# A change to a kernel

A Trainium2 kernel in raw Bass. Each change is traced through the code before it is run; then its result is given, and at the end why.

## The inputs

From the reference program:

~~~python
kernel_name = 'mk_vit_tower_cls_d1_tok_img1024_r4_bb9454'
~~~

The reference program's inputs, by name, type and shape:

~~~text
x: float32 [32, 3, 256, 256]
cls_tok: float32 [1, 1, 256]
L0_tok_scharr: float32 [2, 1, 3, 3]
L0_attn_w_qkv: float32 [256, 768]
L0_attn_b_qkv: float32 [768]
L0_attn_w_out: float32 [256, 256]
L0_attn_b_out: float32 [256]
L0_ffn_clip_x: float32 [1]
L0_ffn_clip_down: float32 [1]
L0_ffn_w_gate: float32 [704, 256]
L0_ffn_w_up: float32 [704, 256]
L0_ffn_w_down: float32 [256, 704]
~~~

## The kernel

This version passes the check below. Parts that the changes do not touch are left out, as marked.

~~~python
import concourse.bass as bass
from concourse import mybir
from contextlib import ExitStack
import numpy as np
B, CH, IMG, D = 32, 3, 256, 256
T = IMG + 1
H, HD = 16, 16
I = 704
P = 128
QT = IMG // P
KC = D // P
KT = 3
# ... lines 13 to 16 left out
QN = [IMG - q for q in Q0]
# ... lines 18 to 24 left out
GB, GR = 8, IMG // 8
# ... lines 26 to 33 left out
TB = 512
NB = B * IMG // TB
# ... lines 36 to 57 left out
def vit_tower(nc, x, cls_tok, scharr, w_qkv, b_qkv, w_out, b_out, clip_x, clip_down,
# ... lines 59 to 61 left out
    gray_dram = [nc.dram_tensor(f"gray_dram{i}", [IMG + 2, IMG + 2], fp32, kind="Internal").ap() for i in range(2)]
    ctx = ExitStack()
    with ctx:
        def sb(name, shape, dt=fp32):
            return ctx.enter_context(nc.sbuf_tensor(name, shape, dt))
        def sem(name):
            return ctx.enter_context(nc.semaphore(name))
        h2 = sb("h2", [P, B * QT, D])
        mean2 = sb("mean2", [P, B * QT])
        rstd2 = sb("rstd2", [P, B * QT])
        colmax = sb("colmax", [P, B * QT + 1])
# ... lines 73 to 76 left out
        one = sb("one", [P, P])
        crow = sb("crow", [1, D])
        cstat = sb("cstat", [1, 6 + 2])
        wgT, wuT = sb("wgT", [P, KC, I], bf16), sb("wuT", [P, KC, I], bf16)
# ... lines 81 to 88 left out
        def sb(name, shape, dt=fp32):
            return attention.enter_context(nc.sbuf_tensor(name, shape, dt))
        xin = [sb(f"xin{i}", [P, CH, QT, IMG]) for i in range(2)]
# ... lines 92 to 96 left out
        qx = kqr[:, 2 * KC * T:2 * KC * T + KC * IMG].rearrange("p (c t) -> p c t", c=KC)
        kpart = sb("kpart", [P, 3, KC, T], bf16)
        qpart = sb("qpart", [P, 3, KC, IMG], bf16)
# ... lines 100 to 112 left out
        gray = sb("gray", [P, QT, IMG])
        gst = sb("gst", [3 * GK, GB, IMG])
        habs = sb("habs", [P, QT, 2, IMG])
# ... lines 116 to 134 left out
        qr = sb("qr", [P, KC, IMG])
        kst = [sb(f"kst{i}", [SR + 2, H, T], bf16) for i in range(2)]
        qst = [sb(f"qst{i}", [SR + 2, H, IMG], bf16) for i in range(2)]
# ... lines 138 to 140 left out
        mpart = [sb(f"mpart{i}", [H, IMG], bf16) for i in range(2)]
        prob = sb("prob", [P, 2, 4, 512])
        yun = sb("yun", [P, 4, IMG])
        early = yun[:, 0, 0:C_END - C_MS]
        yn = sb("yn", [P, KC, IMG])
        den = sb("den", [P, H * IMG // P])
        rec = sb("rec", [H, IMG])
        sel = sb("sel", [P, 2 * P])
        def pb(name, shape):
            return attention.enter_context(nc.psum_tensor(name, shape, fp32))
        SX = pb("SX", [P, 2, 512])
        ST = pb("ST", [P, 2, 512])
# ... lines 153 to 188 left out
        max_done = sem("max_done")
# ... lines 190 to 208 left out
        def wait(eng, s, b, per, k):
            if isinstance(b, int):
                if 0 <= b < B:
# ... lines 212 to 214 left out
        def wait2(eng, s, b, par, per):
            if not isinstance(b, int):
                eng.wait_ge(s[par], (b - par) * (per // 2) + per)
            elif 0 <= b < B:
                eng.wait_ge(s[par], per * (b // 2 + 1))
        def valid(b):
            return not isinstance(b, int) or 0 <= b < B
        LAST = 6
        HEAD, TAIL = 8, B - 2
        def pipeline(eng, step, head=HEAD, tail=TAIL, end=B + LAST):
# ... lines 225 to 240 left out
        w_pe, w_copied = sem("w_pe"), sem("w_copied")
# ... lines 242 to 247 left out
        NW0, NW2 = 3, B + LAST - 2
        block = attention.enter_context(nc.Block())
        @block.sync
        def _(sp):
# ... lines 252 to 262 left out
            sp.dma_start(bv_row[:, :], b_qkv[2 * D:3 * D].rearrange("(o n) -> o n", o=1).broadcast_to([P, D])
                         ).then_inc(s_bias, 16)
            sp.dma_start(bo_row[:, :], b_out.rearrange("(o n) -> o n", o=1).broadcast_to([P, D])).then_inc(s_bias, 16)
# ... lines 266 to 268 left out
            GP = IMG + 2
            for g in gray_dram:
                for at, k in ((0, IMG + 1), (IMG * GP + IMG + 1, IMG + 3)):
                    sp.dma_start(bass.AP(g.tensor, at, [[GP * GP, 1], [1, k]]), zero[0:1, 0:k]).then_inc(s_zero, 16)
                sp.dma_start(bass.AP(g.tensor, IMG + 1, [[GP, P], [P * GP, QT], [1, 2]]),
# ... lines 274 to 278 left out
            def load_late():
# ... lines 280 to 287 left out
                for i in range(2):
                    sp.dma_start(vaug[i][KW - 1:KW, KT - 1, :, HD:HD + 1], one[0:1, 0:H],
                                 allow_slow_non_contiguous=True).then_inc(s_late, 16)
            def load_down():
                sp.wait_ge(gray_step, 2 * (B - 1))
                sp.dma_start(wraw[2][:, :, :], w_down.rearrange("(k p) i -> p k i", p=P)).then_inc(w_loaded[2], 16)
                for i, c in enumerate((clip_x, clip_down)):
                    sp.dma_start(clip[:, i:i + 1], c.rearrange("(o n) -> o n", o=1).broadcast_to([P, 1])
# ... lines 296 to 301 left out
            def step(n, par):
# ... lines 303 to 313 left out
                if valid(bW):
                    wait(sp, gray_step, bW, 2, 2)
                    wait(sp, gst_loaded, bC - 1, 96, 96)
                    for t in range(QT):
                        sp.dma_start(gray_dram[odd][1 + P * t:1 + P * t + P, 1:1 + IMG],
# ... lines 319 to 324 left out
                if valid(bW):
# ... lines 326 to 329 left out
                    for dx in range(3):
                        for row, k, at in ((0, GR, GR * dx), (GR, 2, 3 * GR + 2 * dx)):
                            src = bass.AP(gray_dram[odd].tensor, dx + row * (IMG + 2),
                                          [[IMG + 2, k], [GR * (IMG + 2), GB], [1, IMG]])
# ... lines 334 to 358 left out
                if isinstance(n, int) and n == B:
# ... lines 360 to 362 left out
        def _(pool):
# ... lines 364 to 371 left out
            fill(one[:, :], 1.0)
# ... lines 373 to 386 left out
            def select(b, g):
                if valid(b):
# ... lines 389 to 391 left out
                    p = prob[:, g % 2, :, 0:2 * IMG].rearrange("p j (k q) -> p j k q", k=2)[:, :, :, 0:P - 1]
                    nc.gpsimd.affine_select(p, p, [[0, 4], [-1, 2], [1, P - 1]], ALU.is_ge, 0.0, base=1,
                                            channel_multiplier=-1).then_inc(sel_done, 1)
            def step(n, par):
                bC, bP, bS, bT, bO = n - 2, n - 3, n - 4, n - 5, n - 6
                select(bT, 1)
                if valid(bS):
                    wait(pool, v_first, bS, 2, 1)
                    row = vcls[:, :].rearrange("p (h d) -> p h d", d=HD)
                    unit = one[0:1, 0:HD].rearrange("p (o d) -> p o d", o=1).broadcast_to([1, H, HD])
# ... lines 402 to 453 left out
        def _(act):
            for dx in range(3):
                tap = scharr[:, 0, :, dx].rearrange("(o f) y -> o f y", o=1)
                act.dma_start(taps[GR * dx:GR * dx + GR, :, :], tap.broadcast_to([GR, 2, 3]),
                              allow_slow_non_contiguous=True).then_inc(s_taps, 16)
                act.dma_start(taps[3 * GR + 2 * dx:3 * GR + 2 * dx + 2, :, :], tap.broadcast_to([2, 2, 3]),
# ... lines 460 to 466 left out
            def place_weights(tiles):
                for i in tiles:
                    w, k = TW[i]
                    act.wait_ge(w_pe, i + 1)
                    if w < 2:
                        dst = (wgT, wuT)[w][:, :, P * k:P * k + IW[k]]
                        src = SX[:, i % 2, 0:2 * P].rearrange("p (c i) -> p c i", c=KC)[:, :, 0:IW[k]]
                        nc.scalar.activation(dst, src, ACT.Copy, bias=-MAGIC).then_inc(w_copied, 1)
                    else:
                        src = (SX, ST)[k]
# ... lines 477 to 481 left out
            def step(n, par):
# ... lines 483 to 489 left out
                def exponential(b, u):
                    if valid(b):
# ... lines 492 to 498 left out
                        nc.scalar.activation(prob[:, g % 2, 2 * (u % 2):2 * (u % 2) + 2, 0:QEND],
                                             ST[:, :, 0:QEND], ACT.Exp).then_inc(exp_done, 1)
                def keys(m):
                    if valid(bP):
# ... lines 503 to 507 left out
                        nc.scalar.activation(kpart[:, 0, m, 1:T], M[m][:, 0:IMG], ACT.Identity, bias=bias
                                             ).then_inc(kx_ready, 1)
                        nc.scalar.activation(kx[:, m, 1:T], M[m][:, 0:IMG], ACT.Identity, bias=bias
                                             ).then_inc(kx_ready, 1)
                def queries(m):
                    if valid(bP):
# ... lines 514 to 517 left out
                        nc.scalar.activation(qpart[:, 0, m, :], M[0][:, 0:IMG], ACT.Identity,
                                             bias=bq4[:, m:m + 1], scale=HD ** -0.5).then_inc(qx_ready, 1)
                        nc.scalar.activation(qx[:, m, :], M[0][:, 0:IMG], ACT.Identity,
# ... lines 521 to 563 left out
                if valid(bC):
# ... lines 565 to 567 left out
                    nc.scalar.copy(xT[:, :, 0:1], xt[:, :, IMG - 1:IMG])
# ... lines 569 to 576 left out
                if isinstance(n, int) and n == B + 2:
                    act.wait_ge(clip_loaded, 16 * 2)
                    nc.scalar.activation(sg[:, :], clip[:, :], ACT.Exp, scale=-1.0).then_inc(sig_act, 1)
                if isinstance(n, int) and n == NW2:
# ... lines 581 to 583 left out
        def _(dve):
# ... lines 585 to 669 left out
            def class_largest():
# ... lines 671 to 674 left out
                nc.vector.tensor_reduce(colmax[0:1, B * QT:B * QT + 1], x2[0:1, 0, :], AX.X, ALU.max,
                                        apply_absolute_value=True).then_inc(s_cst, 1)
                dve.wait_ge(s_cst, 13)
            def maxima(b, u):
                if valid(b):
# ... lines 680 to 683 left out
                    nc.vector.tensor_reduce(mneg[:, 0, u // 4, 0, at], SX[:, :, S0:S0 + P + 1], AX.X, ALU.max,
                                            negate=True)
                    nc.vector.tensor_reduce(mneg[:, 1, u // 4, 0, at], SX[:, :, S1:S1 + T], AX.X, ALU.max,
                                            negate=True).then_inc(max_done, 1)
                    if u % 4 == 3:
                        m = mneg[:, :, u // 4, 0, :]
                        wait(dve, max_done, b, 8, u + 1)
# ... lines 691 to 694 left out
            def split(b, half_):
                if valid(b):
                    wait(dve, mT_done, b, 2, half_ + 1)
                    wait(dve, m_loaded[half_], b - 1, 16, 16)
                    nc.vector.tensor_copy(mpart[half_][:, :], M[1][0:H, 0:IMG]).then_inc(msplit, 1)
            bo2 = bo_row[:, :].rearrange("p (o d) -> p o d", o=1).broadcast_to([P, QT, D])
# ... lines 701 to 735 left out
                    wait(dve, rs2_done, b - 1, 1, 1)
                    nc.vector.tensor_scalar(ve2[:, :], ag2[:, :, 1], EPS, None, ALU.add).then_inc(ln2, 2)
            def step(n, par):
                bC, bP, bS, bT, bO = n - 2, n - 3, n - 4, n - 5, n - 6
                odd = 1 - par
                split(bT, 1)
                maxima(bS, 0)
                if valid(bO):
                    wait(dve, den_moved, bO, 64, 64)
                    nc.vector.reciprocal(den[:, :], den[:, :]).then_inc(rec_done, 1)
                maxima(bS, 1)
                maxima(bS, 2)
                edge_tile(bC, 0)
                if valid(bO):
                    wait(dve, rec_spread, bO, 1, 1)
                    wait(dve, y_moved, bO, 64, 64)
                    wait(dve, out_done, bO - 1, 1, 1)
                    nc.vector.tensor_tensor(yn[:, :, :], yun[:, 0:4:2, :],
                                            G[:, 1, :].rearrange("p (c t) -> p c t", c=KC), ALU.mult
                                            ).then_inc(yn_done, 1)
                maxima(bS, 3)
                edge_tile(bC, 1)
                split(bS, 0)
                edge_stats(bC)
                maxima(bS, 4)
                edge_kept(bC)
                if isinstance(n, int) and n == 2:
                    class_stats()
                    quantise(0, range(NW0, IT))
                if isinstance(n, int) and n == 3:
                    dve.wait_ge(s_init, N_INIT)
                    scales(1)
                    quantise(1, range(IT))
                maxima(bS, 5)
                if valid(bO):
                    wait(dve, out_done, bO, 1, 1)
                    nc.vector.tensor_tensor(h2[:, rows2(bO), :], h2[:, rows2(bO), :],
                                            M[0][:, :].rearrange("p (t d) -> p t d", t=QT), ALU.add
                                            ).then_inc(ln2, 1)
                maxima(bS, 6)
                resid_stats(bO)
                if valid(bP):
                    wait(dve, v_done, bP, 1, 1)
                    wait(dve, pv_done, bT, 4, 4)
                    va = vaug[odd]
                    wait2(dve, v_placed, bP - 1, par, 16)
                    nc.vector.tensor_tensor(vlast[:, :], M[1][0:1, 0:D], bv_row[0:1, :], ALU.add).then_inc(v_last, 1)
                    for k in range(QT):
                        nc.vector.tensor_tensor(va[:, k, :, 0:HD],
                                                M[1][:, D * k:D * k + D].rearrange("p (h d) -> p h d", d=HD),
                                                bv_row[:, :].rearrange("p (h d) -> p h d", d=HD), ALU.add
                                                ).then_inc(v_first, 1)
                maxima(bS, 7)
                if valid(bO):
                    wait(dve, rs2_done, bO, 1, 1)
                    for t in range(QT):
                        nc.vector.tensor_scalar(x2[:, t, :], h2[:, row_of(bO, t), :].rearrange("p o d -> p (o d)"),
                                                ag2[:, t, 0:1], rstd2[:, row_of(bO, t)],
                                                ALU.subtract, ALU.mult).then_inc(x2_step, 1)
                    wait(dve, x2_step, bO, XS, 2)
                    nc.vector.tensor_reduce(colmax[:, rows2(bO)], x2[:, :, :], AX.X, ALU.max,
                                            apply_absolute_value=True)
                    nc.vector.tensor_reduce(mean2[:, rows2(bO)], ag2[:, :, 0:1], AX.X, ALU.max).then_inc(x2_step, 2)
                if isinstance(n, int) and n == 3:
                    class_largest()
                if isinstance(n, int) and n == NW2:
                    scales(2)
                    quantise(2, range(KC))
                    dve.wait_ge(gray_step, 2 * B)
                    for k in range(KC):
                        go(nc.vector.tensor_scalar(sdiag[:, k, :], ident, wsc[2][:, k:k + 1], None, ALU.mult))
                    dve.wait_ge(sig_act, 1)
                    go(nc.vector.tensor_scalar(sg[:, :], sg[:, :], 1.0, None, ALU.add))
                    go(nc.vector.reciprocal(sg[:, :], sg[:, :]))
                    go(nc.vector.tensor_scalar(sg[:, :], sg[:, :], 1 / QMAX, None, ALU.mult))
                if isinstance(n, int) and n == B + LAST - 1:
                    dve.wait_ge(w_pe, len(TW) + 1)
                    nc.vector.tensor_copy(sd_row[:, :], SX[:, 1, D:2 * D]).then_inc(w_sd, 1)
            pipeline(dve, step)
        @block.tensor
# ... lines 816 to 821 stand in the diff
                last = mm(G[:, 0, c:c + 1], cls_hat[:, P * c:P * c + P], one[0:1, 0:1], start=True, stop=True)
            last.then_inc(s_cpe, 1)
            pe.wait_ge(s_cst, 5)
            for m in range(KC):
                for c in range(KC):
                    mm(G[:, 0, 4 + m:5 + m], wqkv[:, c, 2 * D + P * m:2 * D + P * m + P], xT[:, c, 0:1],
                       start=c == 0, stop=c == KC - 1)
            for m in range(KC):
                for c in range(KC):
                    mm(G[:, 0, 8 + m:9 + m], wqkv[:, c, D + P * m:D + P * m + P], xT[:, c, 0:1],
                       start=c == 0, stop=c == KC - 1)
# ... lines 833 to 838 stand in the diff
                last = mm(G[0:1, 1, 0:D], ccol[:, m:m + 1], wo[:, m, :], start=m == 0, stop=m == KC - 1)
            last.then_inc(s_cpe, 1)
            def turn(tiles):
                for i in tiles:
                    w, k = TW[i]
                    pe.wait_ge(w_step, w_ready(w, k))
                    if i >= 2:
                        pe.wait_ge(w_copied, i - 1)
                    if w < 2:
                        for c in range(KC):
                            last = nc.tensor.transpose(SX[:, i % 2, P * c:P * c + IW[k]],
                                                       wraw[w][0:IW[k], k, P * c:P * c + P], ident[0:IW[k], 0:IW[k]])
                    else:
                        if k == 0:
                            pe.wait_ge(w_copied, i)
                        for j in range(IT):
                            last = nc.tensor.transpose((SX, ST)[k][0:IW[j], j // 4, P * (j % 4):P * (j % 4) + P],
                                                       wraw[w][:, k, P * j:P * j + IW[j]], ident)
                    last.then_inc(w_pe, 1)
            def step(n, par):
                bC, bP, bS, bT, bO = n - 2, n - 3, n - 4, n - 5, n - 6
                odd = 1 - par
                ends = isinstance(n, int)
                def scores(u):
                    if valid(bS):
                        if u >= 1:
                            wait(pe, max_done, bS, 8, u)
                        else:
                            wait(pe, max_done, bS - 1, 8, 8)
                            wait2(pe, kst_loaded, bS, par, 96)
                            wait2(pe, qst_loaded, bS, par, 96)
                        for r in range(2):
                            for t, at, k in ((1, S1, T), (0, S0, P + 1)):
                                mm(SX[:, r, at:at + k], qst[par][0:SR, 2 * u + r, P * t:P * t + P],
                                   kst[par][0:SR, 2 * u + r, 0:k], start=t == 1, stop=False)
                            o = SX[:, r, S1 + P + 1:S1 + P + 1 + 2 * SD].rearrange("p (t k) -> p t k", t=2)[:, :, 0:P]
                            last = mm(o, ident_b[:, :], mask_s[:, :, :], start=False, stop=True)
                        last.then_inc(s_done, 1)
                def scores_t(b, par_, u):
                    if valid(b):
                        if u >= 1:
                            wait(pe, exp_done, b, 8, u)
                        else:
                            wait(pe, exp_done, b - 1, 8, 8)
                        if u % 4 == 0:
                            wait(pe, m_loaded[u // 4], b, 16, 16)
                        for r in range(2):
                            i = 2 * u + r
                            for k in range(KT):
                                last = mm(ST[0:KEYS[k], r, QAT[k]:QAT[k] + QN[k]],
                                          kst[par_][:, i, KFIRST[k]:KFIRST[k] + KEYS[k]], qst[par_][:, i, Q0[k]:IMG],
                                          start=True, stop=True)
                        last.then_inc(sT_done, 1)
                def outputs(b, par_, g):
                    if valid(b):
                        wait(pe, sel_done, b, 4, g + 1)
                        if g % 2 == 0:
                            wait(pe, yun_ready, b - 1, 2, g // 2 + 1)
                        if g == 2:
                            wait(pe, yn_done, b - 1, 1, 1)
                        if g == 0:
                            wait2(pe, v_placed, b, par_, 16)
                            wait(pe, v_ready, b, 1, 1)
                            wait(pe, v_first, b, 2, 2)
                        for k in range(KT):
                            for j in range(4):
                                o = G[32 * j:32 * j + 32, g // 2, IMG * (g % 2) + Q0[k]:IMG * (g % 2) + IMG]
                                last = mm(o, vaug[par_][0:KEYS[k], k, head_at(4 * g + j), :],
                                          prob[0:KEYS[k], g % 2, j, QAT[k]:QAT[k] + QN[k]],
                                          start=k == 0, stop=k == KT - 1)
                        last.then_inc(pv_done, 1)
                def edges(t):
                    if valid(bC):
                        if t == 0:
                            wait(pe, gst_loaded, bC, 96, 96)
                            wait(pe, msplit, bT, 2, 2)
                            if ends:
                                wait(pe, v_first, bS, 2, 2)
                                wait(pe, abs_done, bC - 1, 2, 2)
                        else:
                            wait(pe, kx_ready, bP, 4, 4)
                            if ends:
                                wait(pe, abs_done, bC, 2, 1)
                        for f in range(2):
                            for j in range(4):
                                last = mm(M[1][32 * j:32 * j + 32, IMG * f:IMG * f + IMG], cw[:, f, :],
                                          gst[:, 4 * t + j, :], start=True, stop=True)
                        last.then_inc(conv_done, 1)
                def keys(m):
                    if valid(bP):
                        if m == 0:
                            wait(pe, xT_ready, bP, 1, 1)
                        else:
                            wait(pe, abs_done, bC, 2, 1)
                            if ends:
                                wait(pe, msplit, bT, 2, 2)
                        for c in range(KC):
                            last = mm(M[m][:, 0:IMG], wqkv[:, c, D + P * m:D + P * m + P], xT[:, c, 1:T],
                                      start=c == 0, stop=c == KC - 1)
                        last.then_inc(k_done, 1)
                def queries(m):
                    if valid(bP):
                        if m == 0:
                            wait(pe, kx_ready, bP, 4, 2)
                        else:
                            wait(pe, qx_ready, bP, 4, 2)
                        for c in range(KC):
                            last = mm(M[0][:, 0:IMG], wqkv[:, c, P * m:P * m + P], xT[:, c, 1:T],
                                      start=c == 0, stop=c == KC - 1)
                        last.then_inc(q_done, 1)
                def values():
                    if valid(bP):
                        wait(pe, msplit, bS, 2, 1)
                        if ends:
                            wait(pe, abs_done, bC, 2, 2)
                        for k in range(QT):
                            for c in range(KC):
                                last = mm(M[1][:, D * k:D * k + D], xT[:, c, P * k:P * k + P], wqkv[:, c, 2 * D:3 * D],
                                          start=c == 0, stop=c == KC - 1)
                        last.then_inc(v_done, 1)
                def turn_max(half_):
                    if valid(bS):
                        wait(pe, m_low, bS, 2, half_ + 1)
                        if half_ == 0:
                            wait(pe, abs_done, bC, 2, 2)
                            if ends:
                                wait(pe, kx_ready, bP, 4, 4)
                                wait(pe, msplit, bT, 2, 2)
                        else:
                            wait(pe, v_first, bP, 2, 2)
                            if ends:
                                wait(pe, msplit, bS, 2, 1)
                        for t in range(QT):
                            last = nc.tensor.transpose(M[1][0:H, P * t:P * t + P],
                                                       mneg[:, t, half_, :, :].rearrange("p i h -> p (i h)"), ident)
                        last.then_inc(mT_done, 1)
                def spread_rec():
                    if valid(bO):
                        wait(pe, rec_moved, bO, 16, 16)
                        wait(pe, yun_ready, bO, 2, 2)
                        for c in range(KC):
                            last = mm(G[:, 1, IMG * c:IMG * c + IMG], sel[0:H, P * c:P * c + P],
                                      rec[:, :], start=True, stop=True)
                        last.then_inc(rec_spread, 1)
                def project(t):
                    if valid(bO):
                        if t == 0:
                            wait(pe, yn_done, bO, 1, 1)
                            wait(pe, qx_ready, bP, 4, 4)
                            if ends:
                                wait(pe, ln2, bO - 1, LN, 1)
                        for c in range(KC):
                            last = mm(M[0][:, D * t:D * t + D], yn[:, c, P * t:P * t + P], wop[:, c, :],
                                      start=c == 0, stop=c == KC - 1)
                        if t == QT - 1:
                            last.then_inc(out_done, 1)
                def transposes():
                    if valid(bC):
                        wait(pe, xhat_done, bC, 2, 2)
                        wait(pe, ln2, bO, LN, 1)
                        if ends:
                            wait(pe, qx_ready, bP, 4, 4)
                        for c in range(KC):
                            for t in range(QT):
                                last = nc.tensor.transpose(M[0][:, IMG * c + P * t:IMG * c + P * t + P],
                                                           xhat[:, t, P * c:P * c + P], ident)
                        last.then_inc(xT_done, 1)
                if ends and n == 4:
                    pe.wait_ge(w_copied, 2 * IT)
                    pe.wait_ge(s_init, N_INIT)
                    pe.wait_ge(s_late, 16 * N_LATE)
                    pe.wait_ge(s_cst, 8)
                    pe.wait_ge(s_prep, 11)
                scores(0)
                scores_t(bT, odd, 3)
# ... lines 1014 to 1019 stand in the diff
                scores(2)
                scores_t(bT, odd, 5)
                spread_rec()
                queries(0)
                edges(1)
                scores(3)
                scores_t(bT, odd, 6)
                outputs(bT, odd, 2)
                queries(1)
                turn_max(0)
                scores(4)
                scores_t(bT, odd, 7)
                project(0)
                project(1)
                scores(5)
                scores_t(bS, par, 0)
                outputs(bT, odd, 3)
                scores(6)
                scores_t(bS, par, 1)
                if ends and n == 3:
                    turn(range(0, IT))
                values()
                transposes()
                scores(7)
                scores_t(bS, par, 2)
                outputs(bS, par, 0)
# ... lines 1046 to 1053 stand in the diff
                    pe.wait_ge(w_copied, 2 * IT + 1)
# ... lines 1055 to 1060 stand in the diff
            return ctx.enter_context(nc.sbuf_tensor(name, shape, dt))
        h_dram = nc.dram_tensor("h_dram", [NB, P, IT, TB], fp32, kind="Internal").ap()
        TT = TB // P
        NR = NB - 6
        amx = sb("amx", [P, 2])
        gmx = sb("gmx", [1, 2])
        asc = sb("asc", [P, 2])
        ainv = sb("ainv", [P, 2])
        gsc, usc, hsc = sb("gsc", [P, IT]), sb("usc", [P, IT]), sb("hsc", [P, IT])
        nbias = mean2
        NC = B
        cst2 = sb("cst2", [NC, 2])
        pmax = sb("pmax", [P, NB + 1, IT])
        int8 = mybir.dt.int8
        oy = [sb(f"oy{i}", [P, TT, D]) for i in range(2)]
        xi = [o[:, 0, :].bitcast(int8).rearrange("p (t d) -> p t d", t=TT) for o in oy]
        xb = [o[:, 1:3, :].rearrange("p t d -> p (t d)").bitcast(bf16).rearrange("p (t d) -> p t d", t=TT) for o in oy]
        work = sb("work", [P, IT, TB])
        xqT = [work[:, i, :].bitcast(bf16).rearrange("p (c t) -> p c t", c=KC) for i in range(2)]
        NSI = 4
        silu = work[:, 2:2 + NSI, :]
        ccls = silu[0:NC, NSI - 1, 0:D]
        hb = [sb(f"hb{i}", [P, IT, TB]) for i in range(2)]
        hkept = [sb(f"hkept{i}", [P, IT, TB]) for i in range(NB - NR)]
        hq = [sb(f"hq{i}", [P, IT, TB], bf16) for i in range(2)]
        xqTc = sb("xqTc", [P, KC, NC], bf16)
        hbc, hqc = sb("hbc", [P, IT, NC]), sb("hqc", [P, IT, NC], bf16)
        XP = ctx.enter_context(nc.psum_tensor("XP", [P, 2, 512], fp32))
        XPb = XP[:, :, 0:TB // 2].bitcast(bf16)
        def narrow(h):
            return h[:, 0:A2, :].rearrange("p k t -> p (k t)").bitcast(int8)[:, 0:IT * TB].rearrange(
                "p (k t) -> p k t", k=IT)
        GU = [ctx.enter_context(nc.psum_tensor(f"GU{i}", [P, 2, 512], fp32)) for i in range(3)]
        c_step, c_pe, c_act = sem("c_step"), sem("c_pe"), sem("c_act")
        C_AMX, C_BIAS, C_GMX, C_ASC, C_INV, C_COEF, C_SCALE = 1, 2, 3, 4, 5, 7, 8
        C_CLS, C_CLSQ, C_CLSH, C_PMAX = 11, 13, 14, 15
        C_AMX2, C_GMX2, C_SD, C_HBC, C_LAST = 18, 19, 22, 24, 26
        NPAD = 2 + NB - NR
        xnorm_act = sem("xnorm_act")
        xquant = sem("xquant")
        xq_t, xqT_ready = sem("xq_t"), sem("xqT_ready")
        gu_done, silu_done = sem("gu_done"), sem("silu_done")
        prod_done = sem("prod_done")
        pmax_done = sem("pmax_done")
        h_saved = [sem(f"h_saved{i}") for i in range(2)]
        h_loaded = [sem(f"h_loaded{i}") for i in range(3)]
        hscaled = sem("hscaled")
        hscaled_act = sem("hscaled_act")
        hsc_ready = sem("hsc_ready")
        A2 = 2
        SLOT = (0, 4, 1, 2, 3, 5)
        s_pad = sem("s_pad")
        hq_ready = sem("hq_ready")
        down_done = sem("down_done")
        oscaled = sem("oscaled")
        oy_ready = sem("oy_ready")
        o_saved = [sem(f"o_saved{i}") for i in range(2)]
        oc_saved = sem("oc_saved")
        def waitb(eng, s, b, per, k):
            if not isinstance(b, int) or 0 <= b < NB:
                eng.wait_ge(s, b * per + k)
        def on(b):
            return not isinstance(b, int) or 0 <= b < NB
        def pipe(eng, step):
            for n in range(NB + 2):
                step(n, n % 2)
        def pipe2(eng, step):
            for n in range(NB + 2):
                step(n, n % 2)
        FETCHED = list(range(NR - 2))
        ORDER = [NR - 1, NR - 2]
        for i in FETCHED:
            ORDER.append(i)
            if (i + 1) * (NB - NR) // len(FETCHED) > i * (NB - NR) // len(FETCHED):
                ORDER.append(NR + i * (NB - NR) // len(FETCHED))
        cend = h2[0:NC, TT * ORDER[0], :]
        RING = [work, hb[(NR - 1) % 2], hb[(NR - 2) % 2]]
        USED = [-1, 0, 1]
        for i in range(len(FETCHED) - 3):
            USED.append(ORDER.index(FETCHED[i]))
# ... lines 1141 to 1157 left out
        def _(sp):
# ... lines 1159 to 1193 left out
        def _(pool):
# ... lines 1195 to 1214 left out
        def _(act):
            def class_tokens():
                act.wait_ge(c_pe, 4)
                nc.scalar.activation(xqTc[:, :, :], GU[2][:, 0, TB - KC * NC:TB].rearrange("p (c t) -> p c t", c=KC),
                                     ACT.Copy, bias=-MAGIC).then_inc(c_act, 1)
            def class_silu():
                act.wait_ge(c_step, C_SCALE)
                act.wait_ge(c_pe, 5)
                for k in range(IT):
                    last = nc.scalar.activation(hbc[0:IW[k], k, :], GU[2][0:IW[k], 0, NC * k:NC * k + NC],
# ... lines 1225 to 1239 left out
            def first(n, par):
# ... lines 1241 to 1245 left out
                if on(bG):
                    for k in range(IT):
# ... lines 1248 to 1251 left out
                        nc.scalar.activation(silu[0:IW[k], j % NSI, :], GU[k % 3][0:IW[k], 0, :], ACT.Silu,
# ... lines 1253 to 1264 left out
            def second(n, par):
# ... lines 1266 to 1272 left out
                if on(m):
                    waitb(act, hscaled, m, IT - A2, IT - A2)
                    waitb(act, down_done, m - 2, 2, 2)
                    for i in range(2):
                        half_ = slice(TB // 2 * i, TB // 2 * i + TB // 2)
# ... lines 1278 to 1285 left out
        def _(dve):
# ... lines 1287 to 1307 left out
            go(nc.vector.tensor_copy(cst2[:, :], GU[2][0:NC, 1, 0:2]))
            go(nc.vector.tensor_scalar(ccls[:, :], GU[2][0:NC, 0, 0:D], cst2[:, 0:1], cst2[:, 1:2],
# ... lines 1310 to 1313 left out
            def class_products():
                dve.wait_ge(c_act, 2)
                last_k = IT - 1
                nc.vector.tensor_tensor(hbc[0:IW[-1], last_k, :], hbc[0:IW[-1], last_k, :],
                                        GU[2][0:IW[-1], 1, NC * last_k:NC * last_k + NC], ALU.mult)
                go(nc.vector.tensor_tensor(hbc[:, 0:last_k, :], hbc[:, 0:last_k, :],
                                           GU[2][:, 1, 0:NC * last_k].rearrange("p (k n) -> p k n", k=last_k), ALU.mult),
# ... lines 1321 to 1326 left out
            def first(n, par):
                b = n - 2
                if on(b):
# ... lines 1330 to 1335 left out
                                                       apply_absolute_value=True)
                        if k == IT - 1:
                            last.then_inc(pmax_done, 1)
                    if b == 0:
                        class_products()
                    if 2 <= b < NR:
                        dve.wait_ge(h_saved[par], 32 * (b // 2))
                    for k in range(IT):
                        waitb(dve, silu_done, b, IT, k + 1)
                        nc.vector.tensor_tensor(h[0:IW[k], k, :], silu[0:IW[k], (IT * b + k) % NSI, :],
                                                GU[k % 3][0:IW[k], 1, :], ALU.mult).then_inc(prod_done, 1)
                        if k >= 1:
                            largest(k - 1)
                    largest(IT - 1)
                    if b == 0:
                        class_largest()
            pipe(dve, first)
            dve.wait_ge(pmax_done, NB)
            go(nc.vector.tensor_reduce(hsc[:, :], pmax[:, :, :].rearrange("p b k -> p k b"), AX.X, ALU.max))
            nc.vector.tensor_tensor(hsc[:, 0:IT - 1], hsc[:, 0:IT - 1], usc[:, 0:IT - 1], ALU.mult)
            go(nc.vector.tensor_tensor(hsc[0:IW[-1], IT - 1:IT], hsc[0:IW[-1], IT - 1:IT],
                                       usc[0:IW[-1], IT - 1:IT], ALU.mult))
            go(nc.vector.tensor_reduce(amx[:, 1:2], hsc[:, :], AX.X, ALU.max), C_AMX2)
            dve.wait_ge(c_pe, 6)
            go(nc.vector.tensor_reduce(gmx[:, 1:2], XP[0:1, 0, 0:P], AX.X, ALU.max), C_GMX2)
            dve.wait_ge(c_pe, 7)
            go(nc.vector.tensor_tensor(asc[:, 1:2], sg[:, 1:2], XP[:, 1, 0:1], ALU.mult))
            go(nc.vector.reciprocal(ainv[:, 1:2], asc[:, 1:2]))
            nc.vector.tensor_scalar(hsc[0:IW[-1], IT - 1:IT], usc[0:IW[-1], IT - 1:IT], ainv[0:IW[-1], 1:2],
                                    None, ALU.mult)
            nc.vector.tensor_scalar(hsc[:, 0:IT - 1], usc[:, 0:IT - 1], ainv[:, 1:2], None, ALU.mult
                                    ).then_inc(hsc_ready, 1)
            dve.wait_ge(hsc_ready, 1)
            def second(n, par):
                m = n - 1
                if on(m):
                    h = h_at(m)
                    if ORDER[m] < NR - 2:
                        dve.wait_ge(h_loaded[ORDER[m] % 3], 32 * (ORDER[m] // 3 + 1))
                    dve.wait_ge(hscaled_act, A2 * (m + 1))
                    for k in range(A2, IT):
                        nc.vector.tensor_scalar(narrow(h)[0:IW[k], SLOT[k], :], h[0:IW[k], k, :], hsc[0:IW[k], k:k + 1],
                                                None, ALU.mult).then_inc(hscaled, 1)
                if n == 1:
                    go(nc.vector.tensor_scalar(sd_row[:, :], sd_row[:, :], asc[:, 1:2], None, ALU.mult), C_SD)
                m = n - 2
                if on(m):
                    if m >= 2:
                        dve.wait_ge(o_saved[par], 32 * (m // 2))
                    for i in range(2):
                        waitb(dve, down_done, m, 2, i + 1)
                        nc.vector.tensor_tensor(oy[par][:, 2 * i:2 * i + 2, :],
                                                GU[i][:, par, :].rearrange("p (t d) -> p t d", t=2),
                                                sd_row2[:, :, :], ALU.mult).then_inc(oscaled, 1)
                    b = ORDER[m]
                    o = oy[par][:, :, :].rearrange("p t d -> p (t d)")
                    waitb(dve, oscaled, m, 2, 2)
                    nc.vector.tensor_tensor(o, o, h2f[:, b * TT * D:(b + 1) * TT * D], ALU.add).then_inc(oy_ready, 1)
                if n == 2:
                    for k in range(IT):
                        last = nc.vector.tensor_scalar(hbc[0:IW[k], k, :], hbc[0:IW[k], k, :], hsc[0:IW[k], k:k + 1],
                                                       MAGIC, ALU.mult, ALU.add)
                    go(last)
                    for k in range(IT):
                        last = nc.vector.tensor_scalar(hbc[0:IW[k], k, :], hbc[0:IW[k], k, :], MAGIC + QMAX,
                                                       MAGIC - QMAX - 1, ALU.min, ALU.max)
                    go(last, C_HBC)
                if n == 6:
                    dve.wait_ge(c_pe, 8)
                    dve.wait_ge(oy_ready, 1)
                    go(nc.vector.tensor_tensor(cend, XP[0:NC, 0, 0:D], sd_row[0:NC, :], ALU.mult))
                    go(nc.vector.tensor_tensor(cend, XP[0:NC, 1, 0:D], cend, ALU.add), C_LAST)
            sd_row2 = sd_row[:, :].rearrange("p (o d) -> p o d", o=1).broadcast_to([P, 2, D])
            pipe2(dve, second)
        @block.tensor
        def _(pe):
            mm = nc.tensor.matmul
            mm(GU[2][0:NC, 0, 0:D], one[0:1, 0:NC], crow[0:1, :], start=True, stop=True)
            mm(GU[2][0:NC, 1, 0:2], one[0:1, 0:NC], cstat[0:1, 6:8], start=True, stop=True).then_inc(c_pe, 1)
            def spread_max(i):
# ... lines 1416 to 1423 stand in the diff
                last = nc.tensor.transpose(GU[2][:, 0, at:at + NC], ccls[:, P * c:P * c + P], ident[0:NC, 0:NC])
            last.then_inc(c_pe, 1)
            def gate_up(k, g, u, x):
                for o, w in ((g, wgT), (u, wuT)):
                    for c in range(KC):
                        last = mm(o, w[:, c, P * k:P * k + IW[k]], x[:, c, :], start=c == 0, stop=c == KC - 1)
                return last
            def class_gate_up():
                pe.wait_ge(c_act, 1)
                for k in range(IT):
                    last = gate_up(k, GU[2][0:IW[k], 0, NC * k:NC * k + NC], GU[2][0:IW[k], 1, NC * k:NC * k + NC], xqTc)
                last.then_inc(c_pe, 1)
            def turn_x(b, par):
                if on(b):
                    waitb(pe, xquant, b, 3, 3)
                    waitb(pe, xqT_ready, b - 1, 1, 1)
                    for c in range(KC):
                        for t in range(TT):
                            last = nc.tensor.transpose(XPb[:, c, P * t:P * t + P], xb[par][:, t, P * c:P * c + P],
                                                       ident_b[:, :])
                    last.then_inc(xq_t, 1)
            def first(n, par):
                bT, bG = n - 1, n - 2
                if n == 2:
                    class_gate_up()
                if on(bG):
                    waitb(pe, xqT_ready, bG, 1, 1)
                    for k in range(IT):
                        if bG == 0 and k == 2:
                            pe.wait_ge(c_step, C_CLSH)
                        if k >= 3:
                            waitb(pe, prod_done, bG, IT, k - 2)
                        else:
                            waitb(pe, prod_done, bG - 1, IT, IT - 2 + k)
                        gate_up(k, GU[k % 3][0:IW[k], 0, :], GU[k % 3][0:IW[k], 1, :], xqT[par]).then_inc(gu_done, 1)
                        if k == 3:
                            turn_x(bT, 1 - par)
                else:
                    turn_x(bT, 1 - par)
# ... lines 1463 to 1468 stand in the diff
                    for i in range(2):
                        waitb(pe, hq_ready, b, 2, i + 1)
                        waitb(pe, oscaled, b - 2, 2, i + 1)
                        for t in range(2):
                            for k in range(IT):
                                tok = P * (2 * i + t)
                                last = mm(GU[i][:, par, D * t:D * t + D], hq[par][:, SLOT[k], tok:tok + P],
                                          wdT[:, k, :], start=k == 0, stop=k == IT - 1)
                        last.then_inc(down_done, 1)
                if n == 4:
                    pe.wait_ge(c_act, 3)
                    mm(XP[0:NC, 1, 0:D], one[0:1, 0:NC], crow[0:1, :], start=True, stop=True)
                    for k in range(IT):
                        last = mm(XP[0:NC, 0, 0:D], hqc[0:IW[k], k, :], wdT[0:IW[k], k, :],
                                  start=k == 0, stop=k == IT - 1)
                    last.then_inc(c_pe, 1)
            pipe2(pe, second)
def kernel(x, cls_tok, L0_tok_scharr, L0_attn_w_qkv, L0_attn_b_qkv, L0_attn_w_out, L0_attn_b_out,
           L0_ffn_clip_x, L0_ffn_clip_down, L0_ffn_w_gate, L0_ffn_w_up, L0_ffn_w_down):
    import concourse.bacc as bacc
    from concourse.bass_utils import run_bass_kernel_spmd
    given = dict(x=x, cls_tok=cls_tok, scharr=L0_tok_scharr, w_qkv=L0_attn_w_qkv, b_qkv=L0_attn_b_qkv,
                 w_out=L0_attn_w_out, b_out=L0_attn_b_out, clip_x=L0_ffn_clip_x, clip_down=L0_ffn_clip_down,
                 w_gate=L0_ffn_w_gate, w_up=L0_ffn_w_up, w_down=L0_ffn_w_down, table=shape_constants())
    nc = bacc.Bacc("TRN2", target_bir_lowering=False, num_devices=1)
    arrays = {f"in_{name}": np.ascontiguousarray(a) for name, a in given.items()}
    args = [nc.dram_tensor(name, a.shape, mybir.dt.from_np(a.dtype), kind="ExternalInput").ap()
            for name, a in arrays.items()]
    result = nc.dram_tensor("result", (B, T, D), mybir.dt.float32, kind="ExternalOutput").ap()
    vit_tower(nc, *args, result)
    return run_bass_kernel_spmd(nc, [arrays], core_ids=[0]).results[0]["result"]
~~~

## The check

Each version is built for the chip and then run in the instruction-level simulator with its race detector on. The run must end, and the outputs must be finite and agree with the reference within bounds. A version can fail by a data race, a semaphore race, a deadlock, NaN or inf, wrong values, a read of memory that it has not written, or a refusal by the build. The simulator fills memory that was never written with NaN and refuses most reads of bytes that still belong to an earlier tile. The race detector takes semaphore waits and drains, with what follows from them, as order. Queue order serves between TensorE's matmuls and transposes, except in the row-tile case below; on another engine it does not order a compute instruction's write after an earlier compute instruction's read, whatever the distance. It also counts as data races, when nothing orders them, two engines on one PSUM bank and 32-partition quadrant, reads included; two matmuls from different row tiles of one tiling mode into one bank and quadrant; and two Pool instructions in which different Q7 cores both read or both write the same 16 partitions, the cores being counted from each operand's start partition. A wait on an engine's compute instruction covers its earlier compute instructions. Most reads of SBUF or PSUM bytes last written under another tensor's name are refused, padding included.

## Change 1, to the kernel above

~~~diff
--- before.py
+++ after.py
@@ -816,6 +816,10 @@
         def _(pe):
             mm = nc.tensor.matmul
             pe.wait_ge(s_init, N_FIRST)
+            def keep_warm(k, bank):
+                for _ in range(k):
+                    mm(bank[:, 0, 0:IMG], one[:, :], one[:, 0:1].broadcast_to([P, IMG]), start=True, stop=True)
+            keep_warm(20, ST)
             pe.wait_ge(s_prep, 10)
             pe.wait_ge(s_cst, 4)
             for c in range(KC):
@@ -833,6 +837,7 @@
             for c in range(KC):
                 last = mm(G[0:1, 1, D:2 * D], xT[:, c, 0:1], wqkv[:, c, 2 * D:3 * D], start=c == 0, stop=c == KC - 1)
             last.then_inc(s_cpe, 1)
+            keep_warm(10, ST)
             pe.wait_ge(s_cst, 6)
             pe.wait_ge(s_kcls, 2)
             for m in range(KC):
@@ -1014,6 +1019,9 @@
                 edges(0)
                 keys(0)
                 scores(1)
+                if ends and n == NW2:
+                    pe.wait_ge(max_done, 8 * B)
+                    keep_warm(6, SX)
                 scores_t(bT, odd, 4)
                 outputs(bT, odd, 1)
                 keys(1)
@@ -1046,8 +1054,10 @@
                 turn_max(1)
                 if ends and n == 3:
                     turn(range(IT, 2 * IT))
+                if ends and n == 2:
+                    keep_warm(8, ST)
                 if ends and n == NW2:
-                    pe.wait_ge(max_done, 8 * B)
+                    keep_warm(14, SX)
                     pe.wait_ge(exp_done, 8 * B)
                     turn(range(2 * IT, len(TW)))
                     pe.wait_ge(w_step, W_READY)
@@ -1055,6 +1065,8 @@
                     for k in range(KC):
                         last = mm(SX[:, 1, D + P * k:D + P * k + P], one[:, :], sdiag[:, k, :], start=True, stop=True)
                     last.then_inc(w_pe, 1)
+                if ends and n == B + LAST - 1:
+                    keep_warm(8, SX)
             pipeline(pe, step)
         attention.close()
         def sb(name, shape, dt=fp32):
@@ -1416,8 +1428,12 @@
                 nc.tensor.transpose(XP[0:1, 0, 0:P], amx[:, i:i + 1], ident).then_inc(c_pe, 1)
                 pe.wait_ge(c_step, (C_GMX, C_GMX2)[i])
                 mm(XP[:, 1, 0:1], one[0:1, :], gmx[:, i:i + 1], start=True, stop=True).then_inc(c_pe, 1)
+            def keep_warm(k):
+                for _ in range(k):
+                    mm(GU[0][:, 0, :], wgT[:, 0, 0:P], wuT[:, 0, 0:TB], start=True, stop=True)
             pe.wait_ge(c_step, C_AMX)
             spread_max(0)
+            keep_warm(12)
             pe.wait_ge(c_step, C_CLSQ)
             for c in range(KC):
                 at = TB - KC * NC + NC * c
@@ -1463,6 +1479,7 @@
             pipe(pe, first)
             pe.wait_ge(c_step, C_AMX2)
             spread_max(1)
+            keep_warm(14)
             def second(n, par):
                 b = n - 2
                 if on(b):
~~~

### Trace

1. The hunks in order.
   - H1: a helper `keep_warm(k, bank)` writes `bank[:, 0, 0:IMG]` from `one`. It runs 20 times on ST, right after `pe.wait_ge(s_init, N_FIRST)`.
   - H2: 10 runs on ST before the waits on `s_cst` 6 and `s_kcls` 2.
   - H3: at n == NW2, after `scores(1)`, a wait `max_done` 8*B and 6 runs on SX.
   - H4: at n == 2, 8 runs on ST. At NW2 the end-of-step `max_done` wait is replaced by 14 runs on SX.
   - H5: at n == B + LAST - 1, 8 runs on SX.
   - H6: in the second part, a new `keep_warm(k)` writes `GU[0][:, 0, :]` from wgT and wuT, 12 times after `spread_max(0)`.
   - H7: the same, 14 times after `spread_max(1)`.
   - No semaphore is incremented by any of them.

2. Operand legality of the first helper. The output is [128, 256] fp32, 1024 bytes from the start of bank 0 of a [P, 2, 512] tensor, so it stays in one 2 KiB bank. The stationary operand is `one[:, :]`, 128 x 128 fp32. The moving operand is `one[:, 0:1].broadcast_to([P, IMG])`, 256 columns with step 0 in the free dimension, while the partition dimension keeps its row step. The Trainium skill requires that dim 0 steps one row, that later dims are element steps, and that the output is at most 512 fp32. All three hold.

3. Who writes `one` before H1's read? Pool's `fill(one[:, :], 1.0)` covers all 128 x 128. The kept code already reads `one[0:1, 0:1]` as a PE operand after `s_init` N_FIRST, `s_prep` 10 and `s_cst` 4. H1 now reads it after N_FIRST alone. The definition of N_FIRST and the body of `fill` are left out. The fill of `one` is the first one printed, ahead of the omitted rest of the constants, and N_FIRST is a threshold below the later `N_INIT`. Nothing printed places `one` outside it.

4. Does any other engine use ST while H1, H2 or H4's n == 2 part runs? ST's printed readers are `exponential` and `place_weights` for w == 2, k == 1. Exponentials of batch 0 follow `scores_t(bS, par, 0)` at n = 4, since bS = n - 4. For n = 2, bS = -2 and bT = -3, so nothing is valid. The w == 2 tiles wait until NW2. The turns at n = 3 have w < 2 and use SX. So no printed access to ST precedes n = 4.

5. Could a startup initialisation of ST by DVE or ACT collide with H1? `exponential` reads `ST[:, :, 0:QEND]` on all partitions, while `scores_t` writes only `ST[0:KEYS[k], ...]`. If the last KEYS is short, some partitions need a prior write. KEYS, QEND and the DVE and ACT startup lines are left out. A memset of ST counted beyond N_FIRST would be an unordered bank access, but no such line is printed, so this stays a residual risk.

6. Do the ST dummies disturb later PSUM values? Each uses `start=True`, and the first real `scores_t` also has `start=True`, so the written bits are cleared again. Both writers are TensorE with full rows, hence one row tile; the Trainium skill states that matmuls complete in program order. Class results at startup go to G, a different tensor and bank. Nothing accumulates in ST across the dummies.

7. H3, numbers: NW2 = 32 + 6 - 2 = 36. There bS = 32 is invalid, so `scores(u)` emits nothing; bT = 31 and bO = 30 are valid. The last maxima are for b = 31 at n = 35, and `max_done` rises by one per u, reaching 8 * 32 = 256. The wait therefore follows DVE's last maxima read of SX. The weight copies from SX ended earlier, by `pe.wait_ge(w_copied, 2 * IT)` at n = 4. Bank 0 of SX is free.

8. Can that earlier wait deadlock? `maxima(31, 7)` sits in DVE's step 35. Before it DVE needs `out_done` for bO = 29, `rec_spread` and `s_done` from PE's step 35, all issued before PE reaches step 36. The `v_done` and `pv_done` waits sit under `valid(bP)`, with bP = 32, and are skipped. DVE needs nothing from PE's step 36 to reach 256. The wait is satisfiable.

9. H4 at NW2: removing the end-of-step `max_done` wait loses nothing, because the same wait now stands earlier on the same queue under the same `n == NW2`. `exp_done` 8*B still precedes the turn that writes ST. The 14 dummies write SX bank 0. Tile 12 then transposes into SX after `w_step` and `w_copied` 12. ACT reads SX only after `w_pe` 13, which tile 12's last transpose increments, so the dummies are complete by then.

10. H5: n = 37, the last step since end = 38. DVE at the same step does `tensor_copy(sd_row, SX[:, 1, D:2 * D])`, a live read of SX. Is it the same bank? The dummies write `SX[:, 0, 0:256]`, bytes 0 to 1023. The read is in index 1, bytes 2048 + 1024 to 4095, the next bank. No collision.

11. ACT's copy of tile 12 reads SX, possibly both banks, at step 36. PE passed `pe.wait_ge(w_copied, 2 * IT + 1)`, that is 13, before the sdiag matmuls. Tile 13 is in ST. So ACT is out of SX bank 0 before H5.

12. H6 operands: `wgT[:, 0, 0:P]` is [128, 128] bf16. `wuT[:, 0, 0:TB]` is columns 0 to 511 of 704, in bounds. The output is 512 fp32, exactly one bank. Both weights come from the outer context and were written under these names by `place_weights` (tile k fills from 128k, so k = 0 to 3 fill 512 columns). Their consumption by `gate_up` in this second part rests on the same finished writes.

13. GU[0] during H6: DVE's startup reads are in GU[2], and `spread_max` uses XP. ACT first reads GU[0] after `gu_done` of b = 0, emitted later on PE. The first `gate_up` has `start=True` at c == 0. The closed attention tensors come before this block, and the dummies read no PSUM.

14. H7: the last GU[0] bank 0 reader is ACT's Silu for k = 3 of the last block. DVE waits `silu_done` for each k, then waits `pmax_done` NB, then raises c_step to C_AMX2. PE waits `c_step` C_AMX2 before `spread_max(1)`, so every Silu read and product read is behind it. The second phase next writes `GU[0][:, 0, ...]` at b = 0 with `start=True`; DVE reads it after `down_done`. No printed line rewrites wgT or wuT; the rings are work and hb.

15. Weighing: no wait is lost, none becomes circular, and every printed live reader is in another bank or behind a semaphore. The riskiest new access is H5's SX write beside DVE's SX read, closed by index 0 against index 1, and by `w_copied` 13 for ACT. The residual risk is the left-out startup lines around ST and N_FIRST. The forecast is that the version passes.

Verdict before the run: it passes the check (chance of passing: 80 in 100).

### Result

The version passed the check. It also gave the right result on a Trainium2 chip.

## Why change 1 passed

A near version failed with a data race:

~~~text
PsumBankConflict: PSUM bank conflict (core 0): PE WRITE(ST) and the earlier Activation READ(ST) both use PSUM bank 2, partitions 0-31, and nothing orders them: the earlier instruction is Activation instruction #958 and engine PE is only synchronized with Activation instructions through #957.
Prior Instruction I-2398 : ACT Activation wait:S[w_pe]>=14 out=[dt.bfloat16@wdT_set+128:[[1536, 128], [256, 4], [1, 128]]] in=[dt.float32@ST_set:[[1024, 128], [1, 512]], -12582912, 1, 0] func=ActivationFunctionType.Copy 
[cut]
~~~

From that version to this one:

~~~diff
--- before.py
+++ after.py
@@ -1067,5 +1067,5 @@
                     last.then_inc(w_pe, 1)
                 if ends and n == B + LAST - 1:
-                    keep_warm(8, ST)
+                    keep_warm(8, SX)
             pipeline(pe, step)
         attention.close()
~~~

The place most easily broken is the last dummy run, at `n == B + LAST - 1`. With IT = 6, tiles 12 and 13 are the w == 2 tiles; `src = (SX, ST)[k]` puts tile 12 in SX and tile 13 in ST. PE's last printed wait on those copies is `pe.wait_ge(w_copied, 2 * IT + 1)`, value 13, which covers tile 12's copy and not tile 13's.

`keep_warm(8, SX)` writes SX bank 0, whose last Activation reader is therefore finished. DVE's `tensor_copy(sd_row[:, :], SX[:, 1, D:2 * D])` reads the other bank, index 1.

The near version had `keep_warm(8, ST)`. The message names that pair: a PE write of ST against Activation #958, which waits `w_pe` >= 14, so it is tile 13's copy, while PE is ordered only through #957. Nothing made PE wait for it.

The rule that two engines may not touch one PSUM bank and quadrant unordered comes from the message and the check; the Trainium skill says the chip raises PSUM_COLLISION when such accesses overlap. The other new writes keep their order: at NW2 the `max_done` wait of 256 moved ahead of both SX runs, and `C_AMX2` follows the last reads of GU[0]. The near version on a chip is not run.

The trace in hindsight. The forecast was right. Steps 10 and 11 decided it: index 0 against DVE's index 1, and `w_copied` 13 releasing SX while "Tile 13 is in ST". That split is exactly the one the near version's message shows.

Step 6 said "full rows, hence one row tile"; for `scores_t` the printed extent is SR + 2 rows and SR is left out, so "full rows" was a guess, but both stationary operands start at partition 0, and that makes them one row tile. Steps 3 and 5 rested on the unseen N_FIRST and startup lines; the checker's pass settles both for the simulator, and the separate chip run gave the right result. Step 13 passed over the change of PSUM tensors between the two blocks.

To carry over. When filler matmuls are added to a PSUM tensor at the end of a phase, match the last semaphore value PE waited for against the last reader of that exact tensor and bank; a count of 13 can release one tensor while the reader behind 14 is still in the other.
